# A change to a kernel

A Trainium2 kernel in raw Bass. Each change is traced through the code before it is run; then its result is given, and at the end why.

## The inputs

From the reference program:

~~~python
kernel_name = 'mk_xattn_ffn_d1_seqx_r8_3e4707'
~~~

The reference program's inputs, by name, type and shape:

~~~text
x: float32 [32, 64, 512]
ctx_4096: float32 [32, 64, 512]
pos_BxS2: int32 [32, 64]
mask_BxSxS2_ik0: int32 [32, 64, 64]
L0_xattn_Wq: float32 [512, 4096]
L0_xattn_Wk: float32 [512, 1024]
L0_xattn_Wv: float32 [512, 1024]
L0_xattn_Wo: float32 [4096, 512]
L0_ffn_weight: float32 [512, 512]
L0_ffn_bias: float32 [512]
L0_ffn_gate_w: float32 [8, 512]
L0_ffn_in_channel_scale: float32 [8, 512]
L0_ffn_out_channel_scale: float32 [8, 512]
~~~

## The kernel

This version passes the check below. Parts that the changes do not touch are left out, as marked.

~~~python
import concourse.bass as bass
from concourse import mybir
from contextlib import ExitStack
F32 = mybir.dt.float32
F32R = mybir.dt.float32r
I32 = mybir.dt.int32
ALU = mybir.AluOpType
ACT = mybir.ActivationFunctionType
AX = mybir.AxisListType
def attention_ffn(nc, x, ctx_in, pos, mask, wq, wk, wv, wo, ffn_w, ffn_bias, gate_w, in_scale, out_scale,
                  rope, out):
    B, S, E = x.shape
    D = 128
    H, KVH = wq.shape[1] // D, wk.shape[1] // D
    HG = H // KVH
    NE = gate_w.shape[0]
    MAXPOS = rope.shape[0]
    P = 128
    EC = E // P
    QT = 4
    TILES = B * S // P
    PAIRS = TILES // QT
    BT = PAIRS * P
    SLOTS = QT * KVH
    KQ = 1 + HG
    PROJ = KQ + 1
    CH = PROJ + HG
    RING = 5
    WRING = 3
    TJ = 2
    DUOS = PAIRS // 2
    ROOT_SCALE = float(D) ** -0.25
    MASKED = -1.0e9
    EPS = 1e-5
    V_OWN, V_NEXT = PROJ - 1, CH
    EVEN_STREAM = [0, 1, 2, 3, 6, 4, V_OWN, V_NEXT, 7, 8, 9]
    ODD_STREAM = [0, 1, 2, 3, 6, 7, 4, 8, 9]
    FIRST_STREAM = [0, V_NEXT, V_OWN, 1, 2, 3, 4]
    assert CH == 2 * RING and PROJ % WRING == 0 and BT == 512 and 2 * S == P and KVH == TJ + PAIRS + 2
# ... lines 40 to 47 left out
    with stack:
        def sb(name, shape, dt=F32):
            return stack.enter_context(nc.sbuf_tensor(name, shape, dt))
        def sem(name):
            return stack.enter_context(nc.semaphore(name))
        xT_hi, xT_lo = (sb(n, [P, EC, 2 * BT], F32R) for n in ("xT_hi", "xT_lo"))
        cT_hi, cT_lo = (sb(n, [P, EC, 2 * BT], F32R) for n in ("cT_hi", "cT_lo"))
        acc = sb("acc", [P, 2 * PAIRS, E])
        cosT, sinT = sb("cosT", [P, 2 * BT]), sb("sinT", [P, 2 * BT])
        w_hi, w_lo = (sb(n, [P, WRING, EC, P], F32R) for n in ("w_hi", "w_lo"))
        wo_hi, wo_lo = (sb(n, [P, HG, E], F32R) for n in ("wo_hi", "wo_lo"))
        raw = sb("raw", [P, RING, E])
        qT = sb("qT", [P, HG // 2, 2 * BT])
        kT = sb("kT", [P, BT])
        v_hi, v_lo = (sb(n, [P, PAIRS, 2, D], F32R) for n in ("v_hi", "v_lo"))
# ... lines 63 to 67 left out
        swp = sb("swp", [P, 2, BT])
# ... lines 69 to 85 left out
        gateT = sb("gateT", [P, EC, NE])
        sgnT = sb("sgnT", [P, EC, E], F32R)
# ... lines 88 to 96 left out
        in_raw, out_raw, gate_raw = cosT[:, BT:2 * BT], sinT[:, BT:2 * BT], c_tile
        chunk = [stack.enter_context(nc.psum_tensor(f"chunk{i}", [P, 512], F32)) for i in range(3)]
        aux = stack.enter_context(nc.psum_tensor("aux", [P, 512], F32))
        duo_both, o_both = (stack.enter_context(nc.psum_tensor(n, [P, 2, 512], F32)) for n in ("duo_ps", "o_ps"))
        o_ps = [o_both[:, i, :] for i in range(2)]
        sc_ps, tr_ps = (duo_both[:, i, :] for i in range(2))
# ... lines 103 to 109 stand in the diff
        class FfnBuffers:
            def __init__(self, stat, mv, var, rstd, bank, tile, tile_T, route, routeT, rexp, rmax, rsum, rrec, xs_hi, xs_lo, y):
                self.stat, self.mv, self.var, self.rstd = stat, mv, var, rstd
                self.bank, self.tile, self.tile_T = bank, tile, tile_T
                self.route, self.routeT, self.rexp = route, routeT, rexp
                self.rmax, self.rsum, self.rrec = rmax, rsum, rrec
                self.xs_hi, self.xs_lo, self.y = xs_hi, xs_lo, y
        in_slot = FfnBuffers(f_stat[:, :], f_mv[:, :], f_var[:, :], f_rstd[:, :], aux[:, :], f_tile[:, :], fT[:, :], route[:, :], routeT[:, :], rexp[:, :],
                             rmax[:, :], rsum[:, :], rrec[:, :], xs_hi[:, :], xs_lo[:, :], y[:, :])
        at_end = [FfnBuffers(s_stat[:, p, :], s_mv[:, p, :], s_var[:, p:p + 1], s_rstd[:, p:p + 1],
                             [aux, sc_ps, tr_ps, o_ps[0]][p][:, :], raw[:, p, :], four_tiles[:, p, :],
                             swp[:, 0, bass.ts(p, P)], cT_hi[:, p, 0:P], rows[:, 32 * p:32 * p + NE],
                             rows[:, P + 4 * p:P + 4 * p + 1], rows[:, P + 4 * p + 1:P + 4 * p + 2],
                             rows[:, P + 4 * p + 2:P + 4 * p + 3],
                             xT_hi[:, p, E:2 * E], xT_lo[:, p, E:2 * E],
                             (cosT if p < 2 else sinT)[:, bass.ts(p % 2, E)]) for p in range(PAIRS)]
        HALVES, HALF_BANK = [slice(0, E // 2), slice(E // 2, E)], [o_ps[0], aux]
        assert QT % 2 == 0
        last_wo_hi, last_wo_lo = xT_hi[:, :, 0:E], xT_lo[:, :, 0:E]
        OUT_BANK = [0, 1, 2, 0]
        LAST_BANK = [chunk[0], chunk[1], chunk[2], aux]
# ... lines 131 to 140 left out
        wsplit_hi, wsplit_lo = sem("wsplit_hi"), sem("wsplit_lo")
        proj_done, outproj_done = sem("proj_done"), sem("outproj_done")
        cos_done, sin_done, roped, last_roped = (sem(n) for n in ("cos_done", "sin_done", "roped", "last_roped"))
        v_half, v_h, v_ok = sem("v_half"), sem("v_h"), sem("v_ok")
# ... lines 145 to 150 left out
        x_tr, x_hi, x_lo, c_tr, c_hi, c_lo = (sem(n) for n in ("x_tr", "x_hi", "x_lo", "c_tr", "c_hi", "c_lo"))
# ... lines 152 to 158 left out
        class Slot:
            def __init__(self, q, g, ffn, intake, residual=False, odd=None):
                self.q, self.g = q, g
                self.odd = g % 2 if odd is None else odd
                self.U = q * KVH + g
                n = self.U if isinstance(self.U, int) else None
                self.number = n
                self.proj = n is None or n < SLOTS
                self.attn = n is None or 1 <= n <= SLOTS
                self.wo = n is None or n >= 2
                self.first_attn, self.first_proj = n == 1, n == 0
                self.first_wo = n == 2
                self.after_last = n == SLOTS + 1
                self.ffn, self.intake, self.residual = ffn, intake, residual
                self.past_ffn = intake and isinstance(g, int) and g >= TJ
                side = q % 2
                self.side = side
                self.wo_side = side if not isinstance(g, int) or g >= 2 else 1 - side
                self.new_mask = isinstance(g, int) and g == 0 and (n is None or 0 < n < SLOTS)
        last_attention = Slot(QT, 0, False, False)
        def last_tile(p):
            return TILES - PAIRS + p, PAIRS + p, at_end[p]
        def run_slots(eng, slot, last_tiles):
# ... lines 182 to 184 left out
            last_tiles(Slot(QT, 1, False, False))
        def quarter(eng, slot, q, has_ffn, has_intake):
            first = isinstance(q, int) and q == 0
            slot(Slot(q, 0, False, has_intake and not first))
            slot(Slot(q, 1, False, has_intake and not first))
            with eng.Fori(0, PAIRS // 2) as pair:
                slot(Slot(q, pair * 2 + TJ, has_ffn, first, has_intake, odd=0))
                slot(Slot(q, pair * 2 + TJ + 1, has_ffn, first, has_intake, odd=1))
            slot(Slot(q, KVH - 2, False, has_intake and not first))
            slot(Slot(q, KVH - 1, False, has_intake and not first))
# ... lines 195 to 201 left out
        def loads_of(s):
            if s.first_proj or not s.proj:
                return FIRST_STREAM if s.first_proj else [PROJ + h for h in range(HG)]
            return ODD_STREAM if s.odd else EVEN_STREAM
# ... lines 206 to 208 left out
        def split_count(s, n):
            return n + 1 if s.first_proj else s.U * CH - HG + s.odd + n + 1
# ... lines 211 to 214 left out
        def entry(s, c):
            return (rank(s, c) + s.odd) % WRING
        def proj_count(s, c):
            return s.U * PROJ + s.odd + rank(s, c) + 1
        def proj_bank(s, j):
            return chunk[PROJ_BANK[j]]
        def out_bank(s, p):
            return LAST_BANK[p] if s.number == SLOTS else chunk[OUT_BANK[p]]
        def v_bank(s, i):
            return (FIRST_V_BANK if s.first_proj else V_BANK)[i]
# ... lines 225 to 246 left out
        def wait_alone(eng, semaphore, count):
            eng.wait_ge(semaphore, count)
            eng.sem_inc(waits_passed, 1)
        @block.sync
        def _(sp):
# ... lines 252 to 261 left out
            def load_weights(s):
                for n, c in enumerate(loads_of(s)):
# ... lines 264 to 270 left out
                    if not (s.first_proj and n < RING):
                        sp.wait_ge(wsplit_lo, split_count(s, n) - RING)
                    if is_proj(c):
                        src = (wk_c[:, :, bass.ts(grp, D)] if c == 0 else
                               wv_c[:, :, bass.ts(grp, D)] if c in (V_OWN, V_NEXT) else
                               wq_c[:, :, bass.ts(grp * HG + (c - 1), D)])
                        sp.dma_start(raw[:, r, :].rearrange("p (c n) -> p c n", n=P), src).then_inc(raw_in[r], 16)
                    else:
                        sp.dma_start(raw[:, r, :], wo[bass.ts(grp * HG + (c - PROJ), D), :]).then_inc(raw_in[r], 16)
# ... lines 280 to 284 left out
            def load_mask(q):
                for h in range(2):
                    sp.dma_start(msk[h * S:(h + 1) * S, :, :].rearrange("s n (b t) -> s n b t", b=2),
                                 mask_t[bass.ds(q * PAIRS, PAIRS)].rearrange("n s b t -> s n b t")).then_inc(mask_in, 16)
# ... lines 289 to 299 left out
            def slot(s):
# ... lines 301 to 304 left out
                if s.number == 1:
# ... lines 306 to 309 left out
                if s.number == SLOTS:
                    for h in range(HG):
                        r, _ = ring_use(s, h)
                        sp.wait_ge(wsplit_lo, split_count(s, h) - RING)
                        sp.dma_start(raw[:, r, :], wo[bass.ts((KVH - 1) * HG + h, D), :]).then_inc(raw_in[r], 16)
# ... lines 315 to 318 left out
        def _(pool):
            def gather_rows(dst, positions):
                return nc.gpsimd.indirect_dma_start(dst, None, rope, bass.IndirectOffsetOnAxis(ap=positions, axis=0))
# ... lines 322 to 328 left out
            def split_lo(s, n):
                c, (r, _) = loads_of(s)[n], ring_use(s, n)
                pool.wait_ge(wsplit_hi, split_count(s, n))
                if is_proj(c):
                    hi, lo = (flat(w[:, entry(s, c), :, :]) for w in (w_hi, w_lo))
                else:
                    hi, lo = (wo_hi, wo_lo) if s.proj else (last_wo_hi, last_wo_lo)
                    hi, lo = hi[:, c - PROJ, :], lo[:, c - PROJ, :]
                nc.gpsimd.tensor_tensor(lo, raw[:, r, :], hi.bitcast(F32), ALU.subtract).then_inc(wsplit_lo, 1)
            def rope_sum(s, j):
                pool.wait_ge(sin_done, s.U * KQ + j + 1)
                pool.wait_ge(cos_done, s.U * KQ + j + 1)
# ... lines 341 to 353 left out
                nc.gpsimd.tensor_tensor(row(acc, place), row(acc, place), bias_b[:, :], ALU.add).then_inc(biased, 1)
            def xs_lo_split(f, b):
                pool.wait_ge(xs_h, f + 1)
                nc.gpsimd.tensor_tensor(b.xs_lo, b.tile_T, b.xs_hi.bitcast(F32), ALU.subtract).then_inc(xs_l, 1)
            def add_residual(f, place, b):
                wait_alone(pool, y_mul, f + 1)
# ... lines 360 to 369 stand in the diff
                split_lo(second, 1)
                rope_sum(s, 4)
            def slot(s):
                t, f, residual = jobs_of(s)
                if s.first_proj:
                    return first_projections(s)
# ... lines 376 to 380 left out
                if s.proj:
                    for n in range(2 if s.first_attn else 0, 3):
                        split_lo(s, n)
                if s.ffn:
                    add_bias(*f)
                if s.proj:
                    split_lo(s, 3)
                    split_lo(s, 4)
                    if s.odd:
                        split_lo(s, 5)
                    rope_sum(s, 0)
                    split_lo(s, 6 if s.odd else 5)
                    rope_sum(s, 1)
                    if not s.odd:
                        split_lo(s, 6)
                    split_lo(s, 7)
                if s.ffn:
                    xs_lo_split(f[0], in_slot)
                if s.proj:
                    split_lo(s, 8)
                    rope_sum(s, 2)
                if s.proj and s.odd:
                    rope_sum(s, 3)
                    if s.number != SLOTS - 1:
                        rope_sum(s, 4)
                if s.proj and not s.odd:
                    split_lo(s, 9)
                    split_lo(s, 10)
# ... lines 409 to 412 left out
                if s.number == 1:
# ... lines 414 to 417 left out
                if s.number == SLOTS:
                    for n in range(HG):
                        split_lo(s, n)
# ... lines 421 to 435 left out
                pool.wait_ge(biased, TILES)
                add_residual(*f0)
                add_residual(*f1)
                add_residual(*f2)
            def first_quarter():
# ... lines 441 to 457 stand in the diff
            run_slots(pool, slot, last_tiles)
        @block.scalar
        def _(act):
            def copy(dst, src):
                return nc.scalar.activation(dst, src, ACT.Copy)
            def scaled(dst, src):
                return nc.scalar.activation(dst, src, ACT.Copy, scale=ROOT_SCALE)
            def split_hi(s, n):
                c, (r, use) = loads_of(s)[n], ring_use(s, n)
                act.wait_ge(raw_in[r], 16 * use)
                if is_proj(c):
                    if not (s.first_proj and rank(s, c) < WRING):
                        act.wait_ge(proj_done, proj_count(s, c) - WRING)
                    hi = flat(w_hi[:, entry(s, c), :, :])
                elif s.proj:
                    if s.wo:
                        act.wait_ge(outproj_done, (s.U - 1) * PAIRS)
                    hi = wo_hi[:, c - PROJ, :]
                else:
                    hi = last_wo_hi[:, c - PROJ, :]
                copy(hi, raw[:, r, :]).then_inc(wsplit_hi, 1)
            def v_hi_split(s, i):
                if i == 0:
                    act.wait_ge(v_half, s.U + 2)
                else:
                    act.wait_ge(proj_done, proj_count(s, V_OWN if s.first_proj else V_NEXT))
                copy(two_tiles(v_hi, i), v_bank(s, i)[:, :]).then_inc(v_h, 1)
            def exp_duo(s, d, part=range(8)):
# ... lines 486 to 489 left out
                for k in part:
                    last = nc.scalar.activation(probs[:, d, bass.ts(k, S)], scores[:, 2 * d + k // 4, bass.ts(k % 4, S)], ACT.Exp,
                                                bias=neg_max[:, d, k:k + 1], accum_out=ssum[:, d, k:k + 1])
                if 7 in part:
                    last.then_inc(exped, 1)
# ... lines 495 to 505 left out
            def c_split(t, place):
                act.wait_ge(c_tr, t + 1)
                copy(cT_hi[:, :, span(place * P, P)], by_chunk(aux)).then_inc(c_hi, 1)
# ... lines 509 to 512 left out
            def x_split(t, place):
                act.wait_ge(x_tr, t + 1)
                copy(xT_hi[:, :, span(place * P, P)], by_chunk(aux)).then_inc(x_hi, 1)
            def f_transposed(f, b):
                act.wait_ge(fn_tr, f + 1)
                copy(b.tile_T, b.bank).then_inc(fn_T, 1)
            def router_exp(f, b):
                act.wait_ge(rm_ok, f + 1)
                nc.scalar.activation(b.rexp, b.bank[:, 0:NE], ACT.Exp, bias=b.rmax, accum_out=b.rsum).then_inc(re_ok, 1)
            def route_hi(f, b):
                act.wait_ge(rt_tr, f + 1)
                copy(b.routeT, b.bank[:, 0:P]).then_inc(rt_hi, 1)
# ... lines 525 to 527 left out
            def out_scales(f, b):
# ... lines 529 to 531 left out
                copy(b.y, b.bank).then_inc(osc_ok, 1)
# ... lines 533 to 535 left out
            def store_halves(f, b):
                for i, half_row in enumerate(HALVES):
# ... lines 538 to 541 left out
            def attend_last(s):
                for n in range(HG):
                    split_hi(s, n)
# ... lines 545 to 550 left out
            def first_attention(s):
                ffn_constants()
                split_hi(s, 2)
                split_hi(s, 3)
                exp_duo(s, 0)
                split_hi(s, 4)
                split_hi(s, 5)
                split_hi(s, 6)
                exp_duo(s, 1)
                pT_hi_split(s, 0)
                pT_hi_split(s, 1)
                split_hi(s, 7)
                split_hi(s, 8)
                for p in range(PAIRS):
# ... lines 565 to 571 stand in the diff
                    nc.scalar.activation(fw[:, c, :], fw[:, c, :], ACT.Sign).then_inc(fw_sgn, 1)
                act.wait_ge(sc_in, 16 * 6)
                copy(in_sc[:, :], in_raw[:, :]).then_inc(sc_hi, 1)
                copy(out_sc[:, :], out_raw[:, :]).then_inc(sc_hi, 1)
                second = Slot(0, 1, False, False)
                split_hi(second, 0)
                split_hi(second, 1)
            def slot(s):
                t, f, residual = jobs_of(s)
                if s.number == SLOTS:
# ... lines 582 to 586 left out
                split_hi(s, 0)
                split_hi(s, 1)
                split_hi(s, 2)
# ... lines 590 to 595 left out
                split_hi(s, 3)
                split_hi(s, 4)
                if s.odd:
                    split_hi(s, 5)
# ... lines 600 to 606 left out
                if not s.odd:
                    split_hi(s, 5)
                split_hi(s, 6)
# ... lines 610 to 613 left out
                if s.odd:
                    split_hi(s, 7)
                out_hi(s, 2)
                out_hi(s, 3)
                if s.odd:
                    split_hi(s, 8)
                else:
                    split_hi(s, 7)
                if s.ffn:
                    xs_split(f[0], in_slot)
                if not s.odd:
                    split_hi(s, 8)
                    split_hi(s, 9)
                    split_hi(s, 10)
                if s.ffn:
                    out_scales(f[0], in_slot)
                if not s.odd:
                    v_hi_split(s, 0)
                    v_hi_split(s, 1)
# ... lines 633 to 664 left out
            def ffn_constants():
                act.wait_ge(gate_tr, 1)
                copy(gateT[:, :, :], by_chunk(GATE_BANK)[:, :, 0:NE]).then_inc(gate_ok, 1)
                signs(range(EC // 2))
            def signs(chunks):
                for c in chunks:
                    act.wait_ge(fw_tr, c + 1)
                    copy(sgnT[:, c, :], SGN_BANK[c][:, :]).then_inc(fw_ok, 1)
            def first_quarter():
# ... lines 674 to 694 stand in the diff
            for p in (0, 2):
                nc.scalar.dma_start(acc[:, p, :], row_of(x_t, p)).then_inc(x_first_in[p], 16)
            first_slot = Slot(0, 0, False, False)
            first_quarter()
            act.sem_inc(out_done, 16)
# ... lines 700 to 702 left out
        def _(dve):
# ... lines 704 to 731 left out
            def v_lo_split(s, i):
                dve.wait_ge(v_h, s.U + i + 1)
                lo_of(two_tiles(v_lo, i), v_bank(s, i)[:, :], two_tiles(v_hi, i)).then_inc(v_ok, 1)
# ... lines 735 to 737 left out
            def out_lo(s, p):
                dve.wait_ge(o_hi, (s.U - 1) * PAIRS + p // 2 * 2 + 2)
                lo_of(oT_lo[:, p, :, :].rearrange("p h (b s) -> p b h s", b=2), heads_of_o(p),
                      oT_hi[:, p, :, :].rearrange("p h (b s) -> p b h s", b=2)).then_inc(o_lo, 1)
            def rotate(s, j):
                k = j % 2
                here = span(s.side * BT, BT)
                dst, by_batch = rope_out(j)
                if s.attn and j == 0:
                    dve.wait_ge(scores_done, s.U * DUOS)
                bank = proj_bank(s, j)
                dve.wait_ge(proj_done, proj_count(s, j))
                if s.first_proj:
                    dve.wait_ge(rope_ok, PAIRS)
                if j >= 2:
                    dve.wait_ge(roped, s.U * KQ + j - 1)
                elif not s.first_proj:
                    dve.wait_ge(roped, s.U * KQ - j)
                for to, of in ((slice(0, D // 2), slice(D // 2, D)), (slice(D // 2, D), slice(0, D // 2))):
                    last = nc.vector.tensor_tensor(swp[to, k, :], bank[of, :], sinT[to, here], ALU.mult)
                last.then_inc(sin_done, 1)
                nc.vector.tensor_tensor(dst, by_batch(bank[:, :]), by_batch(cosT[:, here]), ALU.mult).then_inc(cos_done, 1)
            def last_rope_sum(s, j):
                dve.wait_ge(sin_done, s.U * KQ + j + 1)
                dve.wait_ge(cos_done, s.U * KQ + j + 1)
# ... lines 763 to 781 left out
            def c_lo_split(t, place):
                dve.wait_ge(c_hi, t + 1)
                lo_of(cT_lo[:, :, span(place * P, P)], by_chunk(aux), cT_hi[:, :, span(place * P, P)]).then_inc(c_lo, 1)
            def x_lo_split(t, place):
                dve.wait_ge(x_hi, t + 1)
                lo_of(xT_lo[:, :, span(place * P, P)], by_chunk(aux), xT_hi[:, :, span(place * P, P)]).then_inc(x_lo, 1)
# ... lines 788 to 793 left out
            def router_max(f, b):
                dve.wait_ge(lg_done, f + 1)
                nc.vector.tensor_reduce(b.rmax, b.bank[:, 0:NE], AX.X, ALU.max, negate=True).then_inc(rm_ok, 1)
# ... lines 797 to 803 left out
            def route_lo(f, b):
                dve.wait_ge(rt_hi, f + 1)
                lo_of(b.routeT[64:96, :], b.bank[64:96, 0:P], b.routeT[64:96, :]).then_inc(rt_lo, 1)
            def scale_in(f, b):
                dve.wait_ge(isc_done, f + 1)
                nc.vector.tensor_tensor(b.tile_T, b.bank, b.tile_T, ALU.mult).then_inc(xs_ok, 1)
            def finish(f, b):
                dve.wait_ge(f_done, f + 1)
                dve.wait_ge(osc_ok, f + 1)
                nc.vector.tensor_tensor(b.y, b.bank, b.y, ALU.mult).then_inc(y_mul, 1)
            def attend_last(s):
# ... lines 815 to 822 left out
                out_lo(s, 0)
                out_lo(s, 1)
                pT_lo_split(s, 1)
                add_out(s, 3)
            def first_attention(s):
                soft_a(s, 0)
                soft_a(s, 1)
                rotate(s, 0)
                rotate(s, 1)
                soft_b(s, 0)
                soft_b(s, 1)
                rotate(s, 2)
                pT_lo_split(s, 0)
                pT_lo_split(s, 1)
                rotate(s, 3)
                out_lo(s, 0)
                out_lo(s, 1)
                rotate(s, 4)
                out_lo(s, 2)
                out_lo(s, 3)
            def slot(s):
                t, f, residual = jobs_of(s)
                if s.number == SLOTS:
# ... lines 846 to 848 left out
                if s.first_proj:
                    for j in range(1, KQ):
                        rotate(s, j)
                    return scales_lo()
                if s.odd:
                    even = Slot(s.q, s.g - 1, False, False, odd=0)
# ... lines 855 to 877 left out
                if not s.odd:
                    rotate(s, 0)
# ... lines 880 to 887 left out
                if s.odd:
                    rotate(s, 0)
                    if s.ffn:
                        route_lo(f[0], in_slot)
                    if s.intake:
                        x_lo_split(*t)
                    rotate(s, 1)
                    out_lo(s, 0)
                    out_lo(s, 1)
# ... lines 897 to 902 stand in the diff
                        last_rope_sum(s, KQ - 1)
                else:
                    rotate(s, 1)
                    if s.ffn:
                        route_lo(f[0], in_slot)
                    if s.intake:
                        x_lo_split(*t)
                    rotate(s, 2)
                    out_lo(s, 0)
                    if s.ffn:
# ... lines 913 to 920 stand in the diff
                    finish(f[0], in_slot)
                if isinstance(s.g, int) and s.g == 1 and s.proj and s.number != 1:
                    wait_alone(dve, res_in, 16 * PAIRS * s.q)
            def last_tiles(s):
                t0, t1, t2, t3 = (last_tile(p) for p in range(PAIRS))
# ... lines 926 to 934 left out
                out_lo(last_attention, 2)
# ... lines 936 to 938 left out
                out_lo(last_attention, 3)
# ... lines 940 to 968 left out
                for i, half_row in enumerate(HALVES):
# ... lines 970 to 985 left out
            def first_quarter():
# ... lines 987 to 990 left out
                for p in range(PAIRS):
                    dve.wait_ge(c_hi, p + 1)
                    here = bass.ts(p, P)
                    lo_of(cT_lo[:, :, here], by_chunk(C_BANK[p]), cT_hi[:, :, here]).then_inc(c_lo, 1)
                for p in X_ORDER:
                    stats_of(p)
                for k, p in enumerate(X_ORDER):
# ... lines 998 to 1003 left out
                    nc.vector.tensor_scalar(x_first[p][:, :], acc[:, p, :], s_mv[:, p, 0:1], s_rstd[:, p:p + 1],
                                            ALU.subtract, ALU.mult).then_inc(xn_ok, 1)
                first = Slot(0, 0, False, False)
                for k, p in enumerate(X_ORDER):
                    dve.wait_ge(x_hi, k + 1)
# ... lines 1009 to 1016 stand in the diff
                lo_of(out_sc[32:64, :], out_raw[32:64, :], out_sc[32:64, :]).then_inc(sc_lo, 1)
            first_quarter()
            run_slots(dve, slot, last_tiles)
        @block.tensor
        def _(pe):
            def transpose(dst, src):
                return nc.tensor.transpose(dst, src, ident[:, :])
            def transpose_tile(bank, src):
                for c in range(EC):
                    last = transpose(bank[:, bass.ts(c, P)], src[:, bass.ts(c, P)])
                return last
            def split_products(bank, operands, opens=True, closes=True):
                last, n = None, len(operands)
                for i, (a_hi, a_lo, b_hi, b_lo) in enumerate(operands):
                    nc.tensor.matmul(bank, a_hi, b_hi, start=opens and i == 0, stop=False)
                    nc.tensor.matmul(bank, a_hi, b_lo, start=False, stop=False)
                    last = nc.tensor.matmul(bank, a_lo, b_hi, start=False, stop=closes and i == n - 1)
                return last
            def out_proj(s, p, heads=range(HG)):
# ... lines 1036 to 1038 left out
                elif p == 3 and s.number == SLOTS:
                    pe.wait_ge(y_mul, TILES - PAIRS)
                elif p == 3:
                    pe.wait_ge(added, n - 2)
                elif s.after_last:
                    pe.wait_ge(added, (s.U - 3) * PAIRS + p + 1)
                elif p == 0:
                    pe.wait_ge(cos_done, (s.U - 1) * KQ + 3)
                elif p == 1 and s.odd:
                    pe.wait_ge(v_ok, s.U)
                elif p == 1:
                    pe.wait_ge(cos_done, (s.U - 1) * KQ + 4)
                    pe.wait_ge(fw_ok, EC)
                else:
                    pe.wait_ge(cos_done, (s.U - 1) * KQ + 5)
                if p == 0:
                    pe.wait_ge(wsplit_lo, SLOTS * CH if s.after_last else split_count(s, -1))
                pe.wait_ge(o_lo, n + 1)
                hi, lo = (last_wo_hi, last_wo_lo) if s.after_last else (wo_hi, wo_lo)
                last = split_products(out_bank(s, p)[:, :],
                                      [(oT_hi[:, p, h, :], oT_lo[:, p, h, :], hi[:, h, :], lo[:, h, :])
                                       for h in heads], heads[0] == 0, heads[-1] == HG - 1)
                if heads[-1] == HG - 1:
                    last.then_inc(outproj_done, 1)
            def v_rows(s, i):
                if i == 0:
                    pe.wait_ge(wsplit_lo, split_count(s, max(loads_of(s).index(c) for c in (V_OWN, V_NEXT))))
                    if not s.first_proj:
                        pe.wait_ge(cos_done, s.U * KQ + 4)
                elif s.first_proj:
                    pe.wait_ge(x_lo, 1)
                else:
                    pe.wait_ge(o_lo, (s.U - 1) * PAIRS + 2)
                lowest = min(entry(s, V_OWN), entry(s, V_NEXT))
                both = slice(lowest, WRING, 1 if s.first_proj else 2)
                for t in range(2):
                    here = span(s.side * BT + (2 * i + t) * P, P)
                    bank = v_bank(s, i)[:, bass.ts(t, 2 * D)].rearrange("p (g d) -> p g d", g=2)
                    for c in range(EC):
                        nc.tensor.matmul(bank, cT_hi[:, c, here], w_hi[:, both, c, :], start=c == 0, stop=False)
                        nc.tensor.matmul(bank, cT_hi[:, c, here], w_lo[:, both, c, :], start=False, stop=False)
                        last = nc.tensor.matmul(bank, cT_lo[:, c, here], w_hi[:, both, c, :], start=False, stop=c == EC - 1)
                if i == 0:
                    last.then_inc(v_half, 2)
                else:
                    last.then_inc(proj_done, 2)
            def scores_of(s, d):
                n = (s.U - 1) * DUOS + d
                if s.number == SLOTS:
                    pe.wait_ge(roped, SLOTS * KQ - 1)
                    pe.wait_ge(last_roped, 1)
                else:
                    pe.wait_ge(roped, s.U * KQ)
# ... lines 1092 to 1094 left out
                for p in (2 * d, 2 * d + 1):
                    for hp in range(HG // 2):
                        for b in range(2):
                            at, place = 2 * p + b, 4 * (p % 2) + 2 * hp + b
                            for a in range(2):
                                queries = slice(at * P + a * S, at * P + (a + 1) * S)
                                last = nc.tensor.matmul(DUO_BANK[d][a * S:(a + 1) * S, bass.ts(place, S)],
                                                        qT[:, hp, queries], kT[:, bass.ts(at, S)], start=True, stop=True)
                last.then_inc(scores_done, 1)
            def probs_T(s, d):
                n = (s.U - 1) * DUOS + d
                pe.wait_ge(probs_ok, n + 1)
                for k in range(4):
                    last = transpose(DUO_BANK[d][:, bass.ts(k, P)], probs[:, d, bass.ts(k, P)])
                last.then_inc(probs_tr, 1)
            def values(s, d):
# ... lines 1111 to 1116 left out
                for i in range(2):
                    for k, (v, probs_of) in enumerate(((v_hi, pT_hi), (v_hi, pT_lo), (v_lo, pT_hi))):
                        for b in range(2):
                            keys = slice(b * S, (b + 1) * S)
                            last = nc.tensor.matmul(OUTPUTS[d][:, b, bass.ts(i, HG * S)], v[keys, 2 * d + i, s.odd, :], probs_of[keys, d, i, :],
                                                    start=k == 0, stop=k == 2)
                last.then_inc(pv_done, 1)
            def project(s, j):
                if s.first_proj:
                    if j < 2:
                        pe.wait_ge(c_lo if j == 0 else x_lo, PAIRS)
                    elif j == 2:
                        pe.wait_ge(v_ok, 1)
                    else:
                        pe.wait_ge(cos_done, j - 2)
                elif j < 3 and s.wo:
                    pe.wait_ge(added, (s.U - 2) * PAIRS + 2 + j)
                elif j == 0:
                    pe.wait_ge(cos_done, (s.U - 1) * KQ + 4)
                elif j == 1:
                    pe.wait_ge(cos_done, s.U * KQ)
                elif j == 2:
                    pe.wait_ge(cos_done, (s.U - 1) * KQ + 3)
                else:
                    pe.wait_ge(cos_done, s.U * KQ + j - 2)
                n = entry(s, j)
                pe.wait_ge(wsplit_lo, split_count(s, loads_of(s).index(j)))
                src_hi, src_lo = (xT_hi, xT_lo) if j > 0 else (cT_hi, cT_lo)
                here = span(s.side * BT, BT)
                split_products(proj_bank(s, j)[:, :],
                               [(w_hi[:, n, c, :], w_lo[:, n, c, :], src_hi[:, c, here], src_lo[:, c, here])
                                for c in range(EC)]).then_inc(proj_done, 1)
            def t_context(t):
                pe.wait_ge(c_in, 16 * (t - PAIRS + 1))
                transpose_tile(aux, c_tile).then_inc(c_tr, 1)
# ... lines 1152 to 1155 left out
            def t_x(t):
                pe.wait_ge(c_lo, t + 1)
                pe.wait_ge(xn_ok, t + 1)
                transpose_tile(aux, x_tile).then_inc(x_tr, 1)
            def t_f(f, b):
                pe.wait_ge(fn_ok, f + 1)
                transpose_tile(b.bank, b.tile).then_inc(fn_tr, 1)
            def t_logits(f, b):
                pe.wait_ge(fn_T, f + 1)
                for c in range(EC):
                    last = nc.tensor.matmul(b.bank[:, 0:NE], b.tile_T[:, bass.ts(c, P)], gateT[:, c, :],
                                            start=c == 0, stop=c == EC - 1)
                last.then_inc(lg_done, 1)
            def t_route(f, b):
                pe.wait_ge(rt_ok, f + 1)
                transpose(b.bank[:, 0:P], b.route).then_inc(rt_tr, 1)
            def t_in_scales(f, b):
                pe.wait_ge(rt_lo, f + 1)
                for c in range(EC):
                    last = nc.tensor.matmul(b.bank[:, bass.ts(c, P)], in_sc[:, bass.ts(c, P)], b.routeT,
                                            start=True, stop=True)
                last.then_inc(isc_done, 1)
            def t_out_scales(f, b):
                pe.wait_ge(xs_ok, f + 1)
                nc.tensor.matmul(b.bank, b.routeT, out_sc[:, :], start=True, stop=True).then_inc(osc_done, 1)
            def t_product(f, b):
                pe.wait_ge(osc_ok, f + 1)
                pe.wait_ge(xs_l, f + 1)
                for c in range(EC):
                    nc.tensor.matmul(b.bank, b.xs_hi[:, bass.ts(c, P)], sgnT[:, c, :], start=c == 0, stop=False)
                    last = nc.tensor.matmul(b.bank, b.xs_lo[:, bass.ts(c, P)], sgnT[:, c, :],
                                            start=False, stop=c == EC - 1)
                last.then_inc(f_done, 1)
            def attend_last(s):
# ... lines 1190 to 1192 left out
                out_proj(s, 1)
                out_proj(s, 2)
                probs_T(s, 0)
                out_proj(s, 3, range(HG - 1))
                values(s, 0)
# ... lines 1198 to 1204 stand in the diff
                project(s, 0)
                pe.wait_ge(gate_ok, 1)
                pe.wait_ge(fw_ok, EC // 2)
                scores_of(s, 0)
                scores_of(s, 1)
                project(s, 1)
                project(s, 2)
                project(s, 3)
                probs_T(s, 0)
                probs_T(s, 1)
                project(s, 4)
                values(s, 0)
                values(s, 1)
                pe.wait_ge(cos_done, s.U * KQ + 4)
                signs(range(EC // 2, EC))
                pe.wait_ge(sc_lo, 2)
            def slot(s):
                if s.number == SLOTS:
# ... lines 1223 to 1243 left out
                project(s, 0)
                if not s.odd:
                    project(s, 1)
# ... lines 1247 to 1253 left out
                project(s, 1 if s.odd else 2)
# ... lines 1255 to 1258 left out
                project(s, 2 if s.odd else 3)
                if s.ffn:
                    t_in_scales(f, in_slot)
                project(s, 3 if s.odd else 4)
                if s.ffn:
                    t_out_scales(f, in_slot)
                if s.odd:
                    project(s, 4)
                else:
                    v_rows(s, 0)
                if s.ffn:
                    t_product(f, in_slot)
                if not s.odd:
                    v_rows(s, 1)
            def product_hi(f, b):
                pe.wait_ge(osc_ok, f + 1)
                pe.wait_ge(xs_h, f + 1)
                for c in range(EC):
                    nc.tensor.matmul(b.bank, b.xs_hi[:, bass.ts(c, P)], sgnT[:, c, :], start=c == 0, stop=False)
            def product_lo(f, b):
# ... lines 1279 to 1282 left out
                for c in range(EC):
                    last = nc.tensor.matmul(b.bank, b.xs_lo[:, bass.ts(c, P)], sgnT[:, c, :], start=False, stop=c == EC - 1)
                last.then_inc(f_done, 1)
# ... lines 1286 to 1321 left out
            def product_halves(f, b):
# ... lines 1323 to 1325 left out
                for half_row, bank in zip(HALVES, HALF_BANK):
                    for k, xs in enumerate((b.xs_hi, b.xs_lo)):
                        for c in range(EC):
                            last = nc.tensor.matmul(bank[:, half_row], xs[:, bass.ts(c, P)], sgnT[:, c, half_row],
                                                    start=k == 0 and c == 0, stop=k == 1 and c == EC - 1)
                    last.then_inc(half_done, 1)
            def wide_idle_products(s, count):
                pe.wait_ge(added, (s.U - 2) * PAIRS + 2)
                for n in range(count):
                    nc.tensor.matmul(chunk[1][:, :], sgnT[:, 0, 0:P], sgnT[:, n, :], start=True, stop=True)
# ... lines 1336 to 1342 stand in the diff
                nc.tensor.transpose(TABLE_BANK[:, 0:TILES], pos_r, ident[0:TILES, 0:TILES]).then_inc(pos_tr, 1)
# ... lines 1344 to 1357 stand in the diff
                    transpose(bank[:, bass.ts(2 + i, P)], rows_first[:, p, P:2 * P]).then_inc(rows_tr, 1)
            def ffn_constants():
                pe.wait_ge(v_ok, 2)
                pe.wait_ge(x_lo, PAIRS)
                pe.wait_ge(rope_ok, PAIRS)
                pe.wait_ge(gate_in, 16)
                transpose_tile(GATE_BANK, gate_raw).then_inc(gate_tr, 1)
                pe.wait_ge(fw_sgn, EC)
                signs(range(EC // 2))
            def signs(chunks):
                for c in chunks:
                    for o in range(EC):
                        last = transpose(SGN_BANK[c][:, bass.ts(o, P)], fw[:, o, bass.ts(c, P)])
                    last.then_inc(fw_tr, 1)
# ... lines 1372 to 1394 left out
~~~

## The check

Each version is built for the chip and then run in the instruction-level simulator with its race detector on. The run must end, and the outputs must be finite and agree with the reference within bounds. A version can fail by a data race, a semaphore race, a deadlock, NaN or inf, wrong values, a read of memory that it has not written, or a refusal by the build. The simulator fills memory that was never written with NaN and refuses most reads of bytes that still belong to an earlier tile.

## Change 1, to the kernel above

~~~diff
--- before.py
+++ after.py
@@ -103,7 +103,7 @@
         DUO_BANK, TABLE_BANK = [sc_ps, tr_ps], o_ps[1]
         V_BANK, FIRST_V_BANK = [chunk[1], o_ps[0]], [chunk[0], sc_ps]
         OUTPUTS = [o_both, duo_both]
-        C_BANK, X_BANK = [aux, sc_ps, tr_ps, o_ps[0]], [sc_ps, tr_ps, aux, chunk[2]]
+        C_BANK, X_BANK = [aux, sc_ps, tr_ps, o_ps[0]], [o_ps[0], tr_ps, aux, chunk[2]]
         X_ORDER = [0, 2, 1, 3]
         ROWS_BANK, SGN_BANK, GATE_BANK = [o_ps[0], o_ps[1]], [o_ps[0], sc_ps, chunk[1], aux], o_ps[1]
         x_first = [x_tile[:, :], probs[:, 0, :], probs[:, 1, :], y[:, :]]
@@ -360,10 +360,9 @@
                 nc.gpsimd.tensor_tensor(b.y, b.y, row(acc, place), ALU.add).then_inc(y_ok, 1)
             def first_projections(s):
                 second = Slot(0, 1, False, False)
-                split_lo(s, 5)
                 rope_sum(s, 0)
+                split_lo(s, 6)
                 rope_sum(s, 1)
-                split_lo(s, 6)
                 rope_sum(s, 2)
                 split_lo(second, 0)
                 rope_sum(s, 3)
@@ -441,17 +440,17 @@
                 first = Slot(0, 0, False, False)
                 wait_alone(pool, pos_first_ok, 1)
                 for p in range(PAIRS):
-                    if p == 3:
-                        split_lo(first, 0)
-                        split_lo(first, 1)
-                        split_lo(first, 2)
                     gather_rows(rows_first[:, p, :], pos_first[:, p:p + 1]).then_inc(rows_first_in, 16)
+                split_lo(first, 0)
+                split_lo(first, 1)
+                split_lo(first, 2)
                 pool.wait_ge(consts, 1)
                 pool.wait_ge(x_st3, PAIRS)
                 nc.gpsimd.tensor_tensor(s_rstd[:, :], s_var[:, :], half[:, :], ALU.pow).then_inc(x_st4, PAIRS)
                 pool.wait_ge(xn_ok, PAIRS)
                 split_lo(first, 3)
                 split_lo(first, 4)
+                split_lo(first, 5)
                 wait_alone(pool, rows_tr, PAIRS)
                 nc.gpsimd.memset(scores[:, :, :], MASKED).then_inc(fill_ok, 1)
             first_quarter()
@@ -565,7 +564,6 @@
                     out_hi(s, p)
                 signs(range(EC // 2, EC))
             def first_projections(s):
-                split_hi(s, 5)
                 split_hi(s, 6)
                 act.wait_ge(fw_in, 16)
                 for c in range(EC):
@@ -674,21 +672,21 @@
                 for p in range(PAIRS):
                     act.wait_ge(c_tr, p + 1)
                     copy(cT_hi[:, :, bass.ts(p, P)], by_chunk(C_BANK[p])).then_inc(c_hi, 1)
-                    if p == 1:
-                        split_hi(first_slot, 0)
+                split_hi(first_slot, 0)
                 split_hi(first_slot, 1)
                 split_hi(first_slot, 2)
                 split_hi(first_slot, 3)
+                v_hi_split(first_slot, 0)
                 for k, p in enumerate(X_ORDER):
                     act.wait_ge(x_tr, k + 1)
                     copy(xT_hi[:, :, bass.ts(p, P)], by_chunk(X_BANK[p])).then_inc(x_hi, 1)
-                v_hi_split(first_slot, 0)
                 v_hi_split(first_slot, 1)
                 split_hi(first_slot, 4)
                 for i in range(PAIRS // 2):
                     act.wait_ge(rows_tr, 2 * i + 2)
                     scaled(cosT[:, bass.ts(i, 2 * P)], ROWS_BANK[i][:, 0:2 * P])
                     scaled(sinT[:, bass.ts(i, 2 * P)], ROWS_BANK[i][:, 2 * P:4 * P]).then_inc(rope_ok, 2)
+                split_hi(first_slot, 5)
             nc.scalar.dma_start(pos_i, pos.rearrange("(n b) s -> n (b s)", b=2)).then_inc(pos_in, 16)
             for p in (1, 3):
                 nc.scalar.dma_start(c_first[:, p, :], row_of(ctx_t, p)).then_inc(c_first_in[p], 16)
@@ -897,6 +895,9 @@
                     if s.ffn:
                         scale_in(f[0], in_slot)
                     rotate(s, 2)
+                    if s.number == SLOTS - 1:
+                        out_lo(s, 2)
+                        out_lo(s, 3)
                     rotate(s, 3)
                     rotate(s, 4)
                     if s.number == SLOTS - 1:
@@ -913,8 +914,9 @@
                         scale_in(f[0], in_slot)
                     rotate(s, 3)
                     out_lo(s, 1)
-                out_lo(s, 2)
-                out_lo(s, 3)
+                if s.number != SLOTS - 1:
+                    out_lo(s, 2)
+                    out_lo(s, 3)
                 if not s.odd:
                     rotate(s, 4)
                 if s.ffn:
@@ -1009,8 +1011,8 @@
                     here = bass.ts(p, P)
                     lo_of(xT_lo[:, :, here], by_chunk(X_BANK[p]), xT_hi[:, :, here]).then_inc(x_lo, 1)
                 v_lo_split(first, 0)
+                rotate(first, 0)
                 v_lo_split(first, 1)
-                rotate(first, 0)
             def scales_lo():
                 dve.wait_ge(sc_hi, 2)
                 lo_of(in_sc[32:64, :], in_raw[32:64, :], in_sc[32:64, :]).then_inc(sc_lo, 1)
@@ -1198,7 +1200,8 @@
                 out_proj(s, 3, range(HG - 1, HG))
                 probs_T(s, 1)
             def first_projections(s):
-                for j in range(1, KQ):
+                first_query(s)
+                for j in range(2, KQ):
                     project(s, j)
                 ffn_constants()
             def first_attention(s):
@@ -1336,7 +1339,41 @@
             def idle_products(count):
                 for n in range(count):
                     nc.tensor.matmul(chunk[0][:, bass.ts(n % EC, P)], ident[:, :], ident[:, :], start=True, stop=True)
+            def in_turn(bank, w, here, parts):
+                for k, (w_part, src_part, ready, count) in enumerate(parts):
+                    pe.wait_ge(ready, count)
+                    for c in range(EC):
+                        last = nc.tensor.matmul(bank, w_part[:, w, c, :], src_part[:, c, here],
+                                                start=k == 0 and c == 0, stop=k == 2 and c == EC - 1)
+                return last
+            def first_keys(s):
+                pe.wait_ge(wsplit_hi, split_count(s, 0))
+                in_turn(proj_bank(s, 0)[:, :], entry(s, 0), slice(0, BT),
+                        [(w_hi, cT_hi, c_hi, PAIRS), (w_hi, cT_lo, c_lo, PAIRS),
+                         (w_lo, cT_hi, wsplit_lo, split_count(s, 0))]).then_inc(proj_done, 1)
+            def first_query(s):
+                pe.wait_ge(wsplit_lo, split_count(s, loads_of(s).index(1)))
+                in_turn(proj_bank(s, 1)[:, :], entry(s, 1), slice(0, BT),
+                        [(w_hi, xT_hi, x_hi, PAIRS), (w_lo, xT_hi, x_hi, PAIRS),
+                         (w_hi, xT_lo, x_lo, PAIRS)]).then_inc(proj_done, 1)
+            def first_values(s, tile):
+                n = loads_of(s).index(V_OWN)
+                both = slice(entry(s, V_NEXT), entry(s, V_OWN) + 1)
+                here = bass.ts(tile, P)
+                bank = v_bank(s, tile // 2)[:, bass.ts(tile % 2, 2 * D)].rearrange("p (g d) -> p g d", g=2)
+                pe.wait_ge(wsplit_hi, split_count(s, n))
+                for c in range(EC):
+                    nc.tensor.matmul(bank, cT_hi[:, c, here], w_hi[:, both, c, :], start=c == 0, stop=False)
+                    nc.tensor.matmul(bank, cT_lo[:, c, here], w_hi[:, both, c, :], start=False, stop=False)
+                pe.wait_ge(wsplit_lo, split_count(s, n))
+                for c in range(EC):
+                    last = nc.tensor.matmul(bank, cT_hi[:, c, here], w_lo[:, both, c, :], start=False, stop=c == EC - 1)
+                if tile == 1:
+                    last.then_inc(v_half, 2)
+                elif tile == PAIRS - 1:
+                    last.then_inc(proj_done, 2)
             def first_quarter():
+                first = Slot(0, 0, False, False)
                 pe.wait_ge(ident_ok, 2)
                 idle_products(4)
                 pe.wait_ge(pos1, 2)
@@ -1344,14 +1381,16 @@
                 for p in range(PAIRS):
                     pe.wait_ge(c_first_in[p], 16)
                     transpose_tile(C_BANK[p], c_first[:, p, :]).then_inc(c_tr, 1)
-                idle_products(2)
-                project(Slot(0, 0, False, False), 0)
-                v_rows(Slot(0, 0, False, False), 0)
+                idle_products(6)
+                first_keys(first)
+                for tile in range(PAIRS - 1):
+                    first_values(first, tile)
                 for k, p in enumerate(X_ORDER):
                     pe.wait_ge(xn_ok, k + 1)
                     transpose_tile(X_BANK[p], x_first[p]).then_inc(x_tr, 1)
-                v_rows(Slot(0, 0, False, False), 1)
+                first_values(first, PAIRS - 1)
                 pe.wait_ge(rows_first_in, 16 * PAIRS)
+                pe.wait_ge(x_lo, 1)
                 for p in range(PAIRS):
                     bank, i = ROWS_BANK[p // 2], p % 2
                     transpose(bank[:, bass.ts(i, P)], rows_first[:, p, 0:P])
~~~

### Trace

1. The hunks, in order.
 - `X_BANK[0]` moves from `sc_ps` to `o_ps[0]`.
 - Pool `first_projections`: `split_lo(s, 5)` leaves, and 6 moves before `rope_sum(s, 1)`.
 - Pool `first_quarter`: splits 0 to 2 come after all four gathers, and split 5 after split 4.
 - ACT `first_projections`: `split_hi(s, 5)` leaves.
 - ACT `first_quarter`: split 0 comes after all c copies, `v_hi_split(…, 0)` before the x copies, and split 5 after the rope tables.
 - DVE `slot`: for number `SLOTS - 1`, `out_lo` 2 and 3 come before `rotate(s, 3)`.
 - DVE `first_quarter`: `rotate(first, 0)` comes before `v_lo_split(first, 1)`.
 - PE: `first_query` replaces `project(s, 1)`; `in_turn`, `first_keys` and `first_values` are new; `wait_ge(x_lo, 1)` is added before the row transposes.

2. Constants. `CH == 2 * RING` gives `2*HG + 2 = 10`, so HG = 4, KQ = 5, PROJ = 6, V_OWN = 5, V_NEXT = 10. `KVH == TJ + PAIRS + 2` fits PAIRS = 4. FIRST_STREAM indices are 0:K, 1:V_NEXT, 2:V_OWN, 3:q1, 4:q2, 5:q3, 6:q4. Taking the ranks in stream order, the entries are 0,1,2,0,1,2,0. `slice(entry(V_NEXT), entry(V_OWN)+1)` is 1:3, the same as the old `slice(lowest, WRING, 1)`.

3. `PROJ_BANK` is left out, so its values must come from the waits. `out_bank` uses chunks 0,1,2,0. For p = 0, `out_proj` waits `cos_done (U-1)*KQ+3`, the reader of j = 2, so j = 2 is in chunk[0]. For even p = 1 it waits +4, so j = 3 is in chunk[1]. For p = 2 it waits +5, so j = 4 is in chunk[2]. In the first slot, `project` for j = 3 and 4 waits `cos_done` 1 and 2, the readers of j = 0 and j = 1. So j = 0 shares chunk[1] and j = 1 shares chunk[2]. In slot 1, j = 1 waits `cos_done, s.U * KQ`, the prior j = 4 reader, which agrees. The first j = 2 waits `v_ok` 1, and FIRST_V_BANK[0] is chunk[0], which also agrees.

4. `first_keys`: does anything overwrite live data? It writes chunk[1], which holds no C or X tile. It waits `wsplit_hi` 1, `c_hi` 4, `c_lo` 4 and `wsplit_lo` 1 before each use. The three products are the same set in another order, with start on the first and stop on the last. It closes.

5. `first_values`. Tiles 0 and 1 go to chunk[0], tile 2 to `sc_ps` columns 0:256, and tile 3 later to columns 256:512. `sc_ps` was C_BANK[1]; PE has already waited `c_lo` 4, so both readers are finished. X_BANK[0] no longer names `sc_ps`, so the x transposes leave tile 2 alone. Would tile 3's start spoil tile 2? The Trainium skill's PSUM page says the start clears bits over the bank and not data, and tile 2's group is complete. `v_hi_split(1)` waits `proj_done` 3, which is K's 1 plus tile 3's 2. It closes.

6. x transposes. Order 0,2,1,3 writes `o_ps[0]`, `aux`, `tr_ps`, chunk[2]. The first three were C banks, freed by `c_lo` 4. `ROWS_BANK[0]` is `o_ps[0]`, and the new `wait_ge(x_lo, 1)` covers DVE's read of tile 0, which itself followed `x_hi` 1. That hazard closes.

7. `first_query` writes `proj_bank(s, 1)`, chunk[2] by step 3. The last user of chunk[2] is X_BANK[3], the tile at k = 3. Its readers are ACT, `copy(xT_hi…, by_chunk(X_BANK[p])).then_inc(x_hi, 1)` reaching x_hi 4, and DVE, `lo_of(xT_lo…, by_chunk(X_BANK[p]), xT_hi…).then_inc(x_lo, 1)` reaching x_lo 4. The old `project` waited `x_lo, PAIRS` before its first matmul. The new parts are `(w_hi, xT_hi, x_hi, PAIRS), (w_lo, xT_hi, x_hi, PAIRS), (w_hi, xT_lo, x_lo, PAIRS)`. At k = 0, c = 0, PE waits only x_hi 4 and issues a `start=True` matmul over all 512 columns of chunk[2]. DVE starts its read of chunk[2] on that same x_hi 4. Eight matmuls precede the `x_lo` 4 wait.

8. Does another wait order them? PE's prior waits are `wsplit_lo` 4, `rows_first_in`, `x_lo` 1 and `xn_ok` 4.
 - `wsplit_lo` 4 comes from Pool's `split_lo(first, 3)`, behind `x_st3`, `xn_ok` and `wsplit_hi` 4. ACT makes `wsplit_hi` 4 before it copies any x tile.
 - `xn_ok` 4 comes from DVE's normalisation, before the x_lo loop.
 - `x_lo` 1 covers only tile 0, in `o_ps[0]`.
 - The row transposes wait for nothing further; `rows_tr` is signalled by PE to others.
 None carries x_lo 4. The dispatch in `slot` between `first_quarter` and `first_projections` is left out, but the printed waits give no order. The PSUM page also calls simultaneous TensorE and VectorE access to one bank and quadrant a collision. The fault stands: PE's write and DVE's read of chunk[2] are unordered.

9. Might the new waits deadlock earlier? ACT's `split_hi(3)` needs `proj_done` 1 from `first_keys`, which needs splits 0 in hi and lo; ACT makes the former first, and Pool makes the latter after gathers and before any x wait. `v_hi_split(0)` needs v_half 2, made by tile 1, which needs `wsplit_hi` 3 and `wsplit_lo` 3. Both are made beforehand. DVE's normalisation depends on neither V nor the rope tables. Split 4 needs `proj_done` 2, met by 3 after tile 3. Tile 3 follows only the x transposes. It closes.

10. `rotate(first, 0)` before `v_lo_split(first, 1)` waits `rope_ok` 4. ACT makes it after `v_hi_split(1)`, split 4 and `rows_tr` 4. PE's row transposes need only the gathers and x_lo 1, already made. PE's q2 waits `v_ok` 1, made before the rotate. No cycle.

11. Split 5: SP reloads raw[0] after `wsplit_lo` 1; ACT waits for `proj_done` 3 before writing entry 2, after the V products. Pool's split 5 follows `wsplit_hi` 6 and precedes its `rows_tr` wait. Split 6 needs `proj_done` 4 from q1, which does not need Pool past split 3. These close.

12. `out_lo` 2 and 3 in slot SLOTS - 1 keep their count order and wait o_hi. ACT's `out_hi(s, 2)` follows `split_hi(s, 7)`, index 7 being a wo chunk. That needs raw data and previous out projections, not `rotate(s, 3)` of this slot. The placement of `values` on PE is left out; no printed line shows a cycle.

13. Ranking. Semaphore counts and operand order hold elsewhere. The fault met first is the q1 matmul into chunk[2], gated on `x_hi` 4 while DVE's low-part subtraction of x tile 3 still reads that bank. The missing order exists on every schedule, and a race detector should report it before values are compared. The forecast is a data race, with the left-out bank table as the main uncertainty.

Verdict before the run: it fails with a data race (chance of passing: 7 in 100).

### Result

The version failed with a data race.

~~~text
PsumBankConflict: PSUM bank conflict (core 0): PE WRITE(chunk2) and the earlier DVE READ(chunk2) both use PSUM bank 2, partitions 0-31, and nothing orders them: the earlier instruction is DVE instruction #26 and engine PE is only synchronized with DVE instructions through #23.
Prior Instruction I-5175 : DVE TensorTensor wait:S[x_hi]>=4 out=[dt.float32r@xT_lo_set+384:[[4096, 128], [1024, 4], [1, 128]]] in=[dt.float32@chunk2_set:[[512, 128], [1, 512]], dt.float32@xT_hi_set+384:[[4096, 128], [1024, 4], [1, 128]]] op=AluOpType.subtract  update:S[x_lo]++1
Current Instruction I-7815 :  PE Matmult wait:S[x_hi]>=4 out=[dt.float32@chunk2_set:[[512, 128], [1, 512]]] in=[dt.float32r@xT_hi_set:[[4096, 128], [1, 512]], dt.float32r@w_hi_set:[[1536, 128], [1, 128]]] start_tensor_calc=True stop_tensor_calc=False tile_size=(128, 128) tile_position=(0, 0) 
~~~

## Trying a fix

Step 7 found this, and step 8 excluded other orders: PE I-7815 opens chunk2 on `x_hi` 4 while DVE #26, I-5175, subtracts tile 3. Giving chunk[2] to tile 2, second in `X_ORDER`, lets `x_lo` 2 guard `first_query` while keeping its high products early.

~~~diff
--- before.py
+++ after.py
@@ -104,5 +104,5 @@
         V_BANK, FIRST_V_BANK = [chunk[1], o_ps[0]], [chunk[0], sc_ps]
         OUTPUTS = [o_both, duo_both]
-        C_BANK, X_BANK = [aux, sc_ps, tr_ps, o_ps[0]], [o_ps[0], tr_ps, aux, chunk[2]]
+        C_BANK, X_BANK = [aux, sc_ps, tr_ps, o_ps[0]], [o_ps[0], tr_ps, chunk[2], aux]
         X_ORDER = [0, 2, 1, 3]
         ROWS_BANK, SGN_BANK, GATE_BANK = [o_ps[0], o_ps[1]], [o_ps[0], sc_ps, chunk[1], aux], o_ps[1]
@@ -1353,4 +1353,5 @@
                          (w_lo, cT_hi, wsplit_lo, split_count(s, 0))]).then_inc(proj_done, 1)
             def first_query(s):
+                pe.wait_ge(x_lo, 2)
                 pe.wait_ge(wsplit_lo, split_count(s, loads_of(s).index(1)))
                 in_turn(proj_bank(s, 1)[:, :], entry(s, 1), slice(0, BT),
~~~

DVE raises `x_lo` in `X_ORDER`, so count 2 follows its read of chunk[2], and `x_hi` 4 covers ACT's. Tile 3 in aux is released by `x_lo` 4, which `first_query` itself awaits before its last products and `ffn_constants` before the sign transposes. No count changes, and no cycle appears because DVE reaches `x_lo` 2 without q1. The main risk is a later fault in left-out lines or the moved `out_lo` calls that the first stop hid. Chance of passing: 84 in 100.

The patched version passed the check.

The passing run supports the new bank order and the wait together; neither was run alone, and the patched version was not run on a chip. It cures the fault: `chunk[2]` is free before q1 opens it. The change's hunks stay, save that the `X_BANK` line is altered again and `first_query` gets one more wait. Given up is the overlap of q1's first matmuls with the subtraction of tile 2; the change's own `pe.wait_ge(x_lo, 1)` already ruled out tile 0's. They may still run beside those of tiles 1 and 3.

## Why change 1 failed

The rule that decides the case is the PSUM page's: accesses of two engines to one bank and quadrant need an order. In the first kernel `project` waited `x_lo` 4 before q1, which made the operand ready and also freed the bank. By that page a chip can raise `PSUM_COLLISION` and return wrong reads; besides, the matmul overwrites data that DVE still needs, so a chip would be exposed too (not run).

The trace in hindsight. Step 7 decided it, and step 8 ruled out the other waits; the message confirms both. Step 3 inferred `PROJ_BANK` from waits because the table is left out; the message settles the bank of q1. The recount agrees: EC is 4, so eight matmuls precede the `x_lo` 4 wait, and `wsplit_lo` 4 is the first query's count. Two lists are incomplete: step 1 leaves out that `idle_products(2)` becomes `idle_products(6)`, which writes only chunk[0], and step 8 leaves out PE's earlier waits, such as `c_lo` 4. DVE raises `c_lo` 4 before any x subtraction, so step 8's conclusion holds. Most of step 9 is borne out by the failing run: it reached the q1 matmul, so split 3, `v_hi_split(first_slot, 0)` and all four x tile copies on ACT had gone through. Steps 10 and 12 rested partly on left-out lines, and the failing run's message does not settle them. The patched version keeps those hunks and passes, which supports them in the simulator.

To carry over. When a product is split so that its low-part wait moves behind its first matmuls, check whether that wait also freed the destination PSUM bank from its last reader, and not only made the operand ready.
